# A change to a kernel

A Trainium2 kernel in raw Bass. Each change is traced through the code before it is run; then its result is given, and at the end why.

## The inputs

The reference program's inputs, by name, type and shape:

~~~text
x: float32 [8, 256, 512]
ctx_2048: float32 [8, 256, 512]
L0_xattn_Wq: float32 [512, 512]
L0_xattn_Wk: float32 [128, 512]
L0_xattn_Wv: float32 [128, 512]
L0_xattn_Wfc: float32 [512, 512]
L0_xattn_bfc: float32 [512]
L0_ffn_gate_weight: float32 [8, 512]
L0_ffn_gate_w: float32 [8, 352, 512]
L0_ffn_up_w: float32 [8, 352, 512]
L0_ffn_down_w: float32 [8, 512, 352]
L0_ffn_sh_gate_w: float32 [704, 512]
L0_ffn_sh_up_w: float32 [704, 512]
L0_ffn_sh_down_w: float32 [512, 704]
~~~

## The kernel

This version passes the check below. Parts that the changes do not touch are left out, as marked.

~~~python
from contextlib import ExitStack
import concourse.bass as bass
from concourse import mybir
F32 = mybir.dt.float32
BF16 = mybir.dt.bfloat16
I32 = mybir.dt.int32
F16 = mybir.dt.float16
ALU = mybir.AluOpType
ACT = mybir.ActivationFunctionType
AX = mybir.AxisListType
P = 128
D = 512
KD = D // P
BATCH, SEQ = 8, 256
T = BATCH * SEQ
TILES = T // P
HEADS, GROUPS, HD = 32, 8, 16
HPG = HEADS // GROUPS
SCALE = HD ** -0.5
EPS = 1e-5
NE, F = 8, 352
SH = 2
FT = [(0, 128), (128, 128), (256, 96)]
GU_W = KD * 2 * F
HALF = GU_W // 2
CUTS = 2 * (NE + SH)
# ... lines 27 to 32 left out
SLOTS = 2 * T // P + NE - 1
BLOCKS, BT = 4, 512
TPB = BT // P
# ... lines 36 to 40 left out
SIDES, SIDE = 2, P // 2
MG, HH, UB = 2, 2, BT // SEQ
UG = MG * UB
UNITS = BLOCKS * KD
NM = 2 * SIDES * MG * HH * UB
XT_BANKS = (6, 7, 1, 2)
Q_BANKS = ((1, 2, 3, 4),) * 3 + ((2, 3, 4, 2),)
# ... lines 48 to 51 left out
VW = 32
FREE = 16
HELD = 5
CUTS_P2 = CUTS - 2 * HELD
EARLY = TILES // 2
CUT_W = 8
PA, PB, PC = SH * EARLY, SLOTS, SH * (TILES - EARLY)
def build(nc, x, ctxT, wqT, wkvT, wfcT, bfc, gwT, wgu, wdn, out):
    def dram(name, shape, dt=F32):
# ... lines 61 to 67 stand in the diff
    xn2_dram = xn2_rows.rearrange("(t p) d -> t p d", p=P)
    xnT_dram = dram("xnT_dram", (TILES, P, 2 * D), F16)
    slot_y = dram("slot_y", (SLOTS * P, D))
    x_blocks = x.rearrange("(n a p) d -> n p a d", a=TPB, p=P)
# ... lines 72 to 74 left out
    with ExitStack() as ctx:
        def sb(name, shape, dt=F32):
            return ctx.enter_context(nc.sbuf_tensor("sb_" + name, shape, dt))
        def sem(name):
            return ctx.enter_context(nc.semaphore(name))
        psum = ctx.enter_context(nc.psum_tensor("psum", [P, 8 * 512], F32))
        bank = [psum[:, i * 512:(i + 1) * 512] for i in range(8)]
        weights = sb("weights", [P, (NE + SH) * (GU_W + DN_W)])
        GU0, DN0 = 0, NE * GU_W
        SHGU0 = NE * (GU_W + DN_W)
        SHDN0 = SHGU0 + SH * GU_W
        def words(at, n):
            return weights[:, at:at + n]
# ... lines 88 to 97 left out
        q_words, k_words, v_words, p_words = MG * HH * BT // 2, MG * BT // 2, TPB * GROUPS * VW, 2 * HPG * SEQ
        P3_0 = SHGU0 - (KD * D + 4 * D + D)
        at = 0
# ... lines 101 to 106 left out
        P1_0 = at
        assert at <= GU0 + HELD * GU_W
        at = DN0 + (NE - HELD) * DN_W
        KV_0 = at
# ... lines 111 to 120 left out
        at = P1_0
# ... lines 122 to 129 left out
        at += 3 * BT
        max_stage = [words(at + s * HALF, HALF) for s in range(4)]
        at += 4 * HALF
        assert at <= KV_0
        assert P1_0 + HALF <= GU0 + HELD * GU_W
# ... lines 135 to 147 stand in the diff
        rows = sb("rows", [P, 8 * D])
        def row(i):
            return rows[:, i * D:(i + 1) * D]
        ident = sb("ident", [P, P])
# ... lines 152 to 178 left out
        stats = sb("stats", [P, TPB, 6])
        y_scale = stats[:, 0, 0:4]
        mv = sb("mv", [P, TPB, 2])
        var_e = sb("var_e", [P, TPB])
        std = sb("std", [P, TPB])
# ... lines 184 to 195 stand in the diff
        kq_scale, kq_inv, exp_scale = small(112, 5), small(120, 5), small(128, BLOCKS)
        kq_row = [small(136 + s * P, P)[0:1] for s in range(2)]
        mvs = [mv[:], small(400, 2 * TPB).rearrange("p (a c) -> p a c", c=2)]
        rstds, warm = [rstd[:], small(408, TPB)], small(416, TPB)
# ... lines 200 to 205 left out
        res_in, x2_sb, xn2_sb = [row(0), row(1)], [row(2), row(3)], [row(4), row(5)]
        lnT = [row(6), row(7)]
        xb_sb = lnT
        ln16 = [zero_row[:].bitcast(F16), ln16_sb[:].bitcast(F16)]
# ... lines 210 to 216 stand in the diff
        gather_1, gather_2, res_out = [[words((TILES * j + q) * D, D) for q in range(TILES)] for j in range(3)]
        cmp_a = rows[:, 4 * D:6 * D]
        cmp_b = rows[:, 6 * D:8 * D]
# ... lines 220 to 236 left out
        cnt = sb("cnt", [P, 6, NE])
# ... lines 238 to 243 stand in the diff
        p1_i, p2_i = p_i[:, 0, :], p_i[:, 1, :]
        spare = ones[:]
        lane_iota, tok_id = spare[:, 0:P // 2].bitcast(F16), spare[:, P // 2:P // 2 + TILES]
# ... lines 247 to 274 left out
        wq_square, wq_high, wq_low = sem("wq_square"), sem("wq_high"), sem("wq_low")
        kq_max_done, kq_t, kq_all_done, kq_row_done, kq_tt, kq_read, kq_scaled = (
            sem("kq_max_done"), sem("kq_t"), sem("kq_all_done"), sem("kq_row_done"), sem("kq_tt"), sem("kq_read"), sem("kq_scaled"))
        parts_st = [sem(f"parts_st{b}") for b in range(3)]
# ... lines 279 to 293 stand in the diff
        lnt_ready, lnt_evac, gate_ready, gate_evac = sem("lnt_ready"), sem("lnt_evac"), sem("gate_ready"), sem("gate_evac")
# ... lines 295 to 298 left out
        half_max_done, w_max_done, w_max_t, w_max_b0, w_max_b, w_max_tt, scale_done = (
            sem("half_max_done"), sem("w_max_done"), sem("w_max_t"), sem("w_max_b0"), sem("w_max_b"), sem("w_max_tt"), sem("scale_done"))
# ... lines 301 to 323 left out
        GU_BANKS = [(0, 1), (2, 3)]
        Y_BANKS = [4, 5]
        last_hT = [bank[6 + a].bitcast(F16)[:, 0:FP].rearrange("p (j t) -> p j t", j=NF) for a in range(2)]
        XT_BANK, FIRST_ROWS = 7, 4
# ... lines 328 to 336 left out
        def _(sp):
# ... lines 338 to 381 left out
            def load_unit(n, m):
                for side in range(SIDES):
                    for i in range(len(PARTS_Q)):
                        at = SIDE * side + HD * i
                        sp.dma_start(
                            q_st[m][at:at + HD].rearrange("d g h t -> d (g h t)"),
                            q_parts[PARTS_Q[i], m, bass.ds(n, 1)]
                            .rearrange("o (d a x) t -> (o a) d (x t)", d=HD, a=SIDES)[side]).then_inc(st_ld[m], 16)
                        sp.dma_start(
                            k_st[m][at:at + HD].rearrange("d g t -> d (g t)"),
                            k_parts[PARTS_K[i], bass.ds(n, 1)]
                            .rearrange("o (d a x) t -> (o a) d (x t)", d=HD, a=KD)[m]).then_inc(st_ld[m], 16)
            first_units = {(1, 2): 0, (2, 1): 1, (2, 3): 2, (3, 2): 3}
            for n in range(BLOCKS):
# ... lines 396 to 399 left out
                for l in range(KQ):
# ... lines 401 to 403 left out
                    if (n, l) in first_units:
                        if n == 1:
                            for b in range(3):
                                sp.wait_ge(parts_st[b], FREE + 16 * len(range(b, KQ, 3)))
                            sp.wait_ge(kones, 2 * 4)
                        load_unit(0, first_units[n, l])
            for b in range(3):
                sp.wait_ge(parts_st[b], FREE + 16 * len(range(b, BLOCKS * KQ, 3)))
            sp.wait_ge(kq_ready, KQ * BLOCKS)
            def nm_rows(v):
                sp.wait_ge(nm_done, v + 1)
                for part in range(2):
# ... lines 416 to 425 stand in the diff
            sp.dma_start(gw_sb[:], gwT).then_inc(w_fc, 16)
            for u in range(1, UNITS - 3):
                nm_rows(u + 1)
# ... lines 429 to 436 stand in the diff
                if u + 2 < UNITS:
                    nm_rows(u + 2)
# ... lines 439 to 464 stand in the diff
                sp.wait_ge(ln16_done, t + 1)
                sp.dma_start(tile_of(xnT_dram, t), ln16[s]).then_inc(lnt_stored[s], 16)
            def store_x2(t, s):
                sp.wait_ge(x2_done, t + 1)
                sp.dma_start(tile_of(x2_dram, t), x2_sb[s]).then_inc(x2_stored[s], 16)
# ... lines 470 to 499 stand in the diff
            def h_rows(w):
# ... lines 501 to 509 left out
            for s in range(2):
                sp.wait_ge(lnt_stored[s], FREE + 16 * TILES // 2)
                sp.wait_ge(x2_stored[s], FREE + 16 * TILES // 2)
                sp.wait_ge(xn2_stored[s], FREE + 16 * TILES // 2)
# ... lines 514 to 617 left out
        def _(pool):
# ... lines 619 to 659 left out
            def scale_weights(c):
                stage, scale = scaled_weights(c)
                pool.wait_ge(gu_first, c + 1)
                nc.gpsimd.tensor_tensor(stage, stage, scale.broadcast_to([P, HALF]), ALU.mult).then_inc(gu_scaled, 1)
# ... lines 664 to 671 left out
            def cut_weights(c):
# ... lines 673 to 675 left out
                nc.gpsimd.tensor_tensor(high, stage, scale.broadcast_to([P, HALF]), ALU.mult).then_inc(gu_first, 1)
# ... lines 677 to 680 left out
            pool.wait_ge(kq_ready, KQ * BLOCKS)
            pool.wait_ge(scale_done, 1)
            for b in range(3):
                pool.wait_ge(parts_st[b], FREE + 16 * len(range(b, BLOCKS * KQ, 3)))
# ... lines 685 to 690 left out
            def add_bias(t):
                pool.wait_ge(xb_ld[t % 2], t // 2 * 16 + 16)
# ... lines 693 to 707 stand in the diff
                for j, raw in enumerate(pieces):
                    scaled = nc.gpsimd.tensor_tensor(raw, raw, dn_scale[:, e:e + 1].broadcast_to([P, n]), ALU.mult)
                scaled.then_inc(dn_scaled, 1)
                pool.wait_ge(dn_scaled, count)
                for j, raw in enumerate(pieces):
# ... lines 713 to 729 stand in the diff
                dn_second(NE + c, c + 1, [dn_raw((NE + c) % 3)])
# ... lines 731 to 735 left out
            def gather_slot(m):
                if m >= 2:
                    pool.wait_ge(xt_ready, m - 1)
                nc.gpsimd.indirect_dma_start(
                    out=slot_in[m % 2], out_offset=None, in_=xn2_rows,
                    in_offset=bass.IndirectOffsetOnAxis(ap=slot_tok[:, m:m + 1], axis=0)).then_inc(slot_ld[m % 2], 16)
            pool.wait_ge(toks_done, 1)
            for s in range(2):
                pool.wait_ge(xn2_stored[s], FREE + 16 * TILES // 2)
            for m in range(SLOTS):
                gather_slot(m)
            for s in range(2):
                pool.wait_ge(y_st[s], FREE + 16 * ((SLOTS + 1 - s) // 2))
            for q in range(2 * EARLY):
# ... lines 750 to 754 left out
                for to, idx in ((gather_1[q], p1_i), (gather_2[q], p2_i)):
                    nc.gpsimd.indirect_dma_start(
                        out=to, out_offset=None, in_=slot_y,
                        in_offset=bass.IndirectOffsetOnAxis(ap=idx[:, t:t + 1], axis=0)).then_inc(gat_ld[q % 4], 16)
        @block.scalar
        def _(act):
# ... lines 761 to 806 left out
            for n in range(BLOCKS):
# ... lines 808 to 829 left out
                for l in range(1, KQ):
# ... lines 831 to 833 left out
                        h += 1
# ... lines 835 to 845 stand in the diff
                    kt, pair = f // 2, f % 2
                    act.wait_ge(st_ready, G * FILLS + (f + 1))
                    if f == 0 and G >= 2:
# ... lines 849 to 860 stand in the diff
                nc.scalar.activation(ln16[s][:, 0:D], bank[4 + s][:], ACT.Copy, scale=X_SCALE)
                nc.scalar.copy(lnT[s], bank[4 + s][:]).then_inc(lnt_evac, 1)
            def gate_out(t, s):
                act.wait_ge(gate_ready, t + 1)
                nc.scalar.copy(logits[:, bass.ds(t, 1), :], bank[6 + s][:, 0:NE].unsqueeze(1)).then_inc(gate_evac, 1)
            def std2(t):
                act.wait_ge(var_done, t + (BLOCKS + 1))
# ... lines 868 to 876 stand in the diff
                    n = DN_W // len(pieces)
# ... lines 878 to 890 stand in the diff
                if t - 2 < 2 * HELD:
                    first_part(t - 2)
                if t == 2:
                    act.wait_ge(scale_done, 2)
# ... lines 895 to 971 left out
        def _(pe):
            def project_k(n):
# ... lines 974 to 976 left out
                for k in range(KD):
                    if n == 0:
                        pe.wait_ge(c_first[k], 32)
                    mm = nc.tensor.matmul(bank[0], wkv_sb[:, k, 0:P], cxT[n % 2][:, k, :], start=(k == 0), stop=(k == KD - 1))
                mm.then_inc(kq_ready, 1)
            def project_v(n, a):
                for k in range(KD):
                    mm = nc.tensor.matmul(bank[5][:, a * P:(a + 1) * P], cxT[n % 2][:, k, a * P:(a + 1) * P],
# ... lines 985 to 987 left out
            def project_q(n, m, between=None):
# ... lines 989 to 998 left out
                for k in range(KD):
                    for i, (xp, wp) in enumerate(((0, 0), (0, 1), (1, 0))):
                        mm = nc.tensor.matmul(bank[Q_BANKS[n][m]], wq16[:, wp, k, m * P:(m + 1) * P], xnT[n % 2][:, xp, k, :],
# ... lines 1002 to 1011 left out
            def max_fill(v, s, j, qt, banks=(0, 2)):
# ... lines 1013 to 1016 left out
                for side in reversed(range(SIDES)):
                    for h in range(HH):
                        lo, hi = SIDE * side, SIDE * side + STACK
                        mm = nc.tensor.matmul(bank[banks[qt] + side][:, h * SEQ:(h + 1) * SEQ],
# ... lines 1021 to 1029 left out
            def x_transpose(n, a):
# ... lines 1031 to 1036 left out
                for k in range(KD):
                    tr = nc.tensor.transpose(bank[XT_BANKS[a]][:, k * P:(k + 1) * P],
                                             x_in[n % 3][:, a, k * P:(k + 1) * P], ident[:])
                tr.then_inc(xT_ready, 1)
            for n in range(BLOCKS):
                last = n == BLOCKS - 1
# ... lines 1043 to 1071 left out
                pe.wait_ge(xT_free, (n + 1) * TPB)
# ... lines 1073 to 1079 left out
            def score_fill(G, f):
                u, j = G // UG, G % UG
                s, g, b, kt, side = u % 4, j // UB, j % UB, f // 2, f % 2
# ... lines 1083 to 1085 left out
                nc.tensor.matmul(bank[4 + side].rearrange("p (h t) -> p h t", h=HH),
                                 k_st[s][lo:hi, g, b * SEQ + kt * P:b * SEQ + (kt + 1) * P],
                                 q_st[s][lo:hi, g, :, b * SEQ:(b + 1) * SEQ], start=True, stop=True,
                                 tile_position=(lo, 0)).then_inc(st_ready, 1)
            def pv_part(G, kt):
# ... lines 1091 to 1118 stand in the diff
            pe.wait_ge(rest_done, KQ * BLOCKS + 4)
            pe.wait_ge(v_free, BLOCKS + 1)
# ... lines 1121 to 1123 left out
            for G in range(UNITS * UG):
# ... lines 1125 to 1130 left out
                    max_fill(u + 2, (u + 2) % 4, j, 0)
# ... lines 1132 to 1139 stand in the diff
                    score_fill(G + 1, 0)
                if has_max:
                    if G == 0:
                        pe.wait_ge(rest_done, KQ * (BLOCKS + 1))
                    max_fill(u + 2, (u + 2) % 4, j, 1)
# ... lines 1145 to 1152 stand in the diff
                    pe.wait_ge(w_max_done, 1)
                    pe.wait_ge(nm_done, 2)
                    nc.tensor.transpose(bank[7][0:NE + SH, 0:P], w_max[:], ident[:]).then_inc(w_max_t, 1)
                if G == 2:
                    pe.wait_ge(w_max_b, 1)
                    nc.tensor.transpose(bank[7][:, P:P + NE + SH], w_max_first,
# ... lines 1159 to 1180 stand in the diff
                pe.wait_ge(ln2_done, t + 1)
                if not (isinstance(t, int) and t < 2):
                    pe.wait_ge(ln16_done, t - 1)
                for k in range(KD):
                    tr = nc.tensor.transpose(bank[4 + s][:, k * P:(k + 1) * P], xn2_sb[s][:, k * P:(k + 1) * P],
                                             ident[:])
                tr.then_inc(lnt_ready, 1)
            def gate(t, s):
                pe.wait_ge(lnt_evac, t + 1)
                if not (isinstance(t, int) and t < 2):
                    pe.wait_ge(gate_evac, t - 1)
                for k in range(KD):
# ... lines 1193 to 1202 stand in the diff
                else:
                    pe.wait_ge(w_max_b, 2)
                    nc.tensor.transpose(bank[5][:, P:P + NE + SH], w_max_rows,
                                        ident[0:NE + SH, 0:NE + SH]).then_inc(w_max_tt, 1)
            for t in range(2, 4):
# ... lines 1208 to 1228 stand in the diff
                    pe.wait_ge(h_cut, w - 1)
                for which, ready in ((0, g_ready), (1, u_ready)):
                    for k in range(KD):
                        for n, (xp, wp) in enumerate(((0, 0), (0, 1), (1, 0))):
                            mm = nc.tensor.matmul(bank[GU_BANKS[par][which]][:, 0:F],
                                                  x_T[:, xp * D + k * P:xp * D + (k + 1) * P], gu(wp, k, which),
                                                  start=(k == 0 and n == 0), stop=(k == KD - 1 and n == 2))
                    mm.then_inc(ready, 1)
            def down(w, par, n, dn):
# ... lines 1238 to 1240 left out
                for j in range(NF):
                    for n, (hp, wp) in enumerate(((0, 0), (0, 1), (1, 0))):
                        mm = nc.tensor.matmul(bank[Y_BANKS[par]][:], hT[par][:, hp, j, :], dn(wp, j),
                                              start=(j == 0 and n == 0), stop=(j == NF - 1 and n == 2))
                mm.then_inc(dn_done, 1)
# ... lines 1246 to 1255 left out
            def routed_dn(m):
                off = pe.value_load(dn_off[0:1, bass.ds(m, 1)], min_val=0, max_val=(NE - 1) * 2 * DN_W)
                return lambda part, j: weights16[:, bass.ds(off + (2 * DN0 + part * DN_W + j * D), D)]
            def early_up(t, s, n, c):
                if c == 0:
                    pe.wait_ge(sx_ld[s], n * 16 + (16 + MAX_SEEN))
# ... lines 1262 to 1268 stand in the diff
            early_up(0, 0, 0, 0)
            gate(TILES - 2, 0)
            pe.wait_ge(x2_done, TILES)
            ln_transpose(TILES - 1, 1)
# ... lines 1273 to 1285 left out
            def fill_table():
                pe.wait_ge(hot_ready, 1)
                for n in range(2 * TILES):
                    mm = nc.tensor.matmul(bank[XT_BANK][:, 2 * P:2 * P + SLOTS], lane_hot[:, n, :],
                                          block_tok[n // TILES][:, n % TILES, :], start=(n == 0), stop=(n == 2 * TILES - 1))
                mm.then_inc(table_ready, 1)
# ... lines 1292 to 1305 left out
            def slot_transpose(m, s, n):
# ... lines 1307 to 1309 left out
                for k in range(KD):
                    tr = nc.tensor.transpose(bank[XT_BANK][:, k * P:(k + 1) * P], slot_in[s][:, k * P:(k + 1) * P],
# ... lines 1312 to 1366 left out
            for a in range(2):
                for j in range(NF):
                    tr = nc.tensor.transpose(last_hT[a][:, j, :], h16[0][:, a, j * P:(j + 1) * P], ident16)
# ... lines 1370 to 1373 left out
            for j in range(NF):
                for n, (hp, wp) in enumerate(((0, 0), (0, 1), (1, 0))):
                    mm = nc.tensor.matmul(bank[Y_BANKS[0]][:], hT[0][:, hp, j, :], shared_dn(1)(wp, j),
# ... lines 1377 to 1379 left out
        def _(dve):
# ... lines 1381 to 1407 left out
            def norm_block(n):
# ... lines 1409 to 1414 left out
                for a in range(TPB):
                    st = nc.vector.bn_aggr(mean_var[:, a, :], stats[:, a, :])
# ... lines 1417 to 1484 left out
            for n in range(BLOCKS):
# ... lines 1486 to 1527 left out
                        norm_block(3)
# ... lines 1529 to 1546 stand in the diff
                                        apply_absolute_value=True).then_inc(dn_max_done, 1)
            assert CUTS == KQ * BLOCKS
            link = chain(links)
            def expert_scales():
# ... lines 1551 to 1555 left out
                nc.vector.tensor_scalar(w_inv_i[:], w_exp[:], float((TOP_EXP + 10) << 23), None,
                                        ALU.subtract).then_inc(scale_done, 1)
            for G in range(UNITS * UG):
                u, j = G // UG, G % UG
                has_max, has_next = u + 2 < UNITS, u + 1 < UNITS
                if not has_max:
                    dn_abs_max((u - UNITS + 2) * UG + j)
                if has_max:
# ... lines 1564 to 1571 stand in the diff
                                            ALU.max).then_inc(w_max_done, 1)
# ... lines 1573 to 1575 left out
                    nc.vector.tensor_copy(w_max_first, w_max_all[:].broadcast_to([NE + SH, P])).then_inc(w_max_b, 1)
                if has_max:
                    reduce(u + 2, u % 2, j, 1)
                if G == 2:
# ... lines 1580 to 1586 stand in the diff
                nc.vector.scalar_tensor_tensor(ln16[s][:, D:2 * D], bank[4 + s], X_SCALE, ln16[s][:, 0:D],
                                               ALU.mult, ALU.subtract).then_inc(ln16_done, 1)
            def residual_norm(t, s, n):
                link = chain(t * LN2_STEPS + links)
# ... lines 1591 to 1596 stand in the diff
                link(nc.vector.bn_aggr(mv[:, 0, :], stats[:, 0, :]))
                nc.vector.tensor_scalar(var_e[:, 0:1], mv[:, 0, 1:2], EPS, None, ALU.add).then_inc(var_done, 1)
                if not (isinstance(t, int) and t < 2):
                    cut_rows(t - 2, s)
                dve.wait_ge(std_done, t + (BLOCKS + 1))
                newton(link, 1, rstd[:, 0:1])
                dve.wait_ge(xn2_stored[s], n * 16 + FREE)
                nc.vector.tensor_scalar(xn2_sb[s], x2_sb[s], mv[:, 0, 0:1], rstd[:, 0:1],
                                        ALU.subtract, ALU.mult).then_inc(ln2_done, 1)
            def down_scales(link):
# ... lines 1607 to 1610 left out
                nc.vector.tensor_scalar(dn_inv_i[:], dn_exp[:], float(TOP_EXP << 23), None,
                                        ALU.subtract).then_inc(scale_done, 1)
# ... lines 1613 to 1617 left out
            nc.vector.tensor_copy(w_max_rows, dn_max_all[:].broadcast_to([NE + SH, P])).then_inc(w_max_b, 1)
# ... lines 1619 to 1622 left out
            def second_part(h):
                dve.wait_ge(gu_first, CUTS_P2 + h + 1)
                high, low = cut_place(h)
                nc.vector.scalar_tensor_tensor(low, stage_p3[h % 3], w_scale[:, h // 2:h // 2 + 1], high,
# ... lines 1627 to 1632 stand in the diff
            link = route_link = chain(links + LN2_STEPS * TILES)
            def bc(ap, axis, n):
                shape = list(ap.shape)
                return ap.unsqueeze(axis).broadcast_to(shape[:axis] + [n] + shape[axis:])
# ... lines 1637 to 1641 left out
            def hidden_factor(w, par):
# ... lines 1643 to 1646 left out
                nc.vector.reciprocal(h_root[:, par:par + 1], h_scale[:, par:par + 1]).then_inc(h_rooted, 1)
# ... lines 1648 to 1705 left out
            def running_sums():
# ... lines 1707 to 1710 left out
                src, dst, d = run_a, run_b, 1
                while d < TILES:
                    nc.vector.tensor_copy(dst[:, 0:d, :], src[:, 0:d, :])
                    link(nc.vector.tensor_tensor(dst[:, d:, :], src[:, d:, :], src[:, 0:TILES - d, :], ALU.add))
                    src, dst, d = dst, src, 2 * d
# ... lines 1716 to 2068 left out
~~~

## The check

Each version is built for the chip and then run in the instruction-level simulator with its race detector on. The run must end, and the outputs must be finite and agree with the reference within bounds. A version can fail by a data race, a semaphore race, a deadlock, NaN or inf, wrong values, a read of memory that it has not written, or a refusal by the build. The simulator fills memory that was never written with NaN and refuses most reads of bytes that still belong to an earlier tile.

## Change 1, to the kernel above

~~~diff
--- before.py
+++ after.py
@@ -61,7 +61,10 @@
         return nc.dram_tensor(name, shape, dt, kind="Internal").ap()
     q_parts = dram("q_parts", (2, KD, BLOCKS, P, BT), F16)
     k_parts = dram("k_parts", (2, BLOCKS, P, BT), F16)
-    attn_dram = dram("attn_dram", (TILES, P, D))
+    o_parts = dram("o_parts", (BLOCKS, KD, P, BT))
+    o_sums = dram("o_sums", (BLOCKS, KD, MG * HPG, BT))
+    o_recs = dram("o_recs", (BLOCKS, KD, MG * HPG, BT))
+    attnT_dram = dram("attnT_dram", (TILES, P, KD, P))
     xb_dram = dram("xb_dram", (TILES, P, D))
     x2_dram = dram("x2_dram", (TILES, P, D))
     xn2_rows = dram("xn2_rows", (T, D))
@@ -135,13 +138,19 @@
         stage_p2 = [words(P1_0, HALF), words(P3_0 + KD * D, HALF)]
         stage_p3 = [words(KV_0 + s * HALF, HALF) for s in range(2)] + [words(DN0 + DN_W, HALF)]
         assert KV_0 + 2 * HALF <= P3_0
+        assert KV_0 + 4 * k_words + 2 * D <= P3_0
+        V_LAST = P1_0 - v_words
+        assert V_LAST >= GU0 + (HELD - 1) * GU_W and P1_0 + 2 * D <= GU0 + HELD * GU_W and v_words == 2 * D
+        chunk_at = [KV_0 + 4 * k_words, P1_0, V_LAST]
+        chunk_raw, chunk_rec = [words(at, D) for at in chunk_at], [words(at + D, D) for at in chunk_at]
+        def chunk_set(i):
+            return 0 if i < 6 else 1 if i < 3 * KD else 1 + i % 2
         at = P3_0
         wfc_sb = words(at, KD * D).rearrange("p (k n) -> p k n", k=KD)
         at += KD * D
-        a_in = [words(at + s * D, D) for s in range(2)]
-        at += 2 * D
-        oT = [words(at + s * D, D).rearrange("p (k t) -> p k t", k=KD) for s in range(2)]
-        at += 2 * D
+        oT = [words(at + s * D, D).rearrange("p (k t) -> p k t", k=KD) for s in range(TPB)]
+        oT_rows = [words(at + s * D, D) for s in range(TPB)]
+        at += TPB * D
         bfc_sb = words(at, D)
         at += D
         assert at == SHGU0
@@ -184,12 +193,10 @@
         rs_a = sb("rs_a", [P, TPB])
         rs_b = sb("rs_b", [P, TPB])
         rstd = sb("rstd", [P, TPB])
-        attn_u = [row(i).rearrange("p (a n) -> p a n", a=TPB) for i in range(2)]
-        o_raw = [rows[:, at:at + SEQ] for at in (2 * D, 2 * D + SEQ, 5 * D, 5 * D + SEQ)]
+        o_st = [rows[:, 2 * D * s:2 * D * (s + 1)].rearrange("p (g t) -> p g t", g=MG) for s in range(2)]
         def small(at, n):
-            return rows[:, 3 * D + at:3 * D + at + n]
+            return rows[:, 5 * D + at:5 * D + at + n]
         mx = [small(s * NM, NM) for s in range(2)]
-        o_rec = small(2 * NM, TPB * HPG).rearrange("p (a h) -> p a h", a=TPB)
         kq_max, kq_top = small(80, 5), small(96, 5)
         kq_all = [small(88 + s, 1)[0:1] for s in range(2)]
         kq_exp, kq_scale_i, kq_inv_i = small(104, 5).bitcast(I32), small(112, 5).bitcast(I32), small(120, 5).bitcast(I32)
@@ -210,7 +217,7 @@
         w_max_rows = row(6)[0:NE + SH, 0:P]
         tok_in, xT, mid, late = [row(0), row(1)], [row(2), row(3)], [row(4), row(5)], [row(6), row(7)]
         slot_in = late
-        first_xT = [a.bitcast(F16) for a in a_in]
+        first_xT = [a.bitcast(F16) for a in oT_rows[0:2]]
         xT = [x.bitcast(F16) for x in xT]
         late_xT = [x.bitcast(F16) for x in tok_in]
         x16 = late_xT
@@ -238,6 +245,7 @@
         slot_e = sb("slot_e", [P, 1, SLOTS + 1])
         run_c = t_tile[:, 3, :]
         tile_cmp = sb("tile_cmp", [P, (SLOTS + 1) * NE])
+        sum_sb = tile_cmp[:, P:2 * P]
         w1 = sb("w1", [P, TILES])
         w2 = sb("w2", [P, TILES])
         p_i = sb("p_i", [P, 2, TILES], I32)
@@ -279,15 +287,16 @@
         st_ld = [sem(f"st_ld{s}") for s in range(4)]
         kones, v_ones = sem("kones"), sem("v_ones")
         max_ready, max_done, mxt_ready = sem("max_ready"), sem("max_done"), sem("mxt_ready")
-        ot_ready = sem("ot_ready")
         nm_first, nm_done, rec_done = sem("nm_first"), sem("nm_done"), sem("rec_done")
         nm_in = [sem(f"nm_in{s}") for s in range(4)]
         st_ready, exp_done, pv_ready, pv_evac = sem("st_ready"), sem("exp_done"), sem("pv_ready"), sem("pv_evac")
-        attn_done = sem("attn_done")
+        sum_ld, rec_st, chunk_ld, chunk_st = sem("sum_ld"), sem("rec_st"), sem("chunk_ld"), sem("chunk_st")
+        chunk_done, CHUNK_SEEN = wq_low, KD
+        O_ST = 16 * (HPG + 1)
         attn_st = [sem(f"attn_st{s}") for s in range(2)]
-        a_ld = [sem(f"a_ld{s}") for s in range(2)]
+        a_ld, A_SEEN = (kq_t, kq_all_done, kq_row_done, kq_tt), BLOCKS + 1
         r_ld = [sem(f"r_ld{s}") for s in range(2)]
-        ota_ready, ota_evac, fc_ready, xb_done = sem("ota_ready"), sem("ota_evac"), sem("fc_ready"), sem("xb_done")
+        fc_ready, xb_done = sem("fc_ready"), sem("xb_done")
         xb_ld = [sem(f"xb_ld{s}") for s in range(2)]
         xb_st = [sem(f"xb_st{s}") for s in range(2)]
         x2_done, ln2_done = sem("x2_done"), sem("ln2_done")
@@ -416,10 +425,13 @@
                     sp.dma_start(q_st[v % 4][STACK + part:STACK + part + SIDE + 1:SIDE].rearrange("a g h t -> a (g h t)"),
                                  nm[v % 2][:, part, :]).then_inc(nm_in[v % 4], 16)
             def store_attn(u):
-                sp.wait_ge(attn_done, UG * (u + 1))
-                n, m = u // KD, u % KD
-                sp.dma_start(attn_dram[n * TPB:(n + 1) * TPB, :, m * P:(m + 1) * P].rearrange("a p c -> p a c"),
-                             attn_u[u % 2]).then_inc(attn_st[u % 2], 16)
+                sp.wait_ge(pv_evac, MG * (u + 1))
+                n, m, st = u // KD, u % KD, o_st[u % 2]
+                sp.dma_start(o_sums[n, m].rearrange("(g c) t -> c g t", c=HPG),
+                             st[HD:HD + VW * (HPG - 1) + 1:VW]).then_inc(attn_st[u % 2], 16)
+                for c in range(HPG):
+                    sp.dma_start(o_parts[n, m].rearrange("(g c d) t -> c d g t", g=MG, c=HPG)[c],
+                                 st[VW * c:VW * c + HD]).then_inc(attn_st[u % 2], 16)
             nm_rows(1)
             sp.dma_start(wfc_sb, wfcT).then_inc(w_fc, 16)
             sp.dma_start(bfc_sb, bfc.partition_broadcast(P)).then_inc(w_fc, 16)
@@ -429,8 +441,11 @@
                 sp.wait_ge(pv_ready, u * UG)
                 load_unit((u + 3) // KD, (u + 3) % KD)
                 store_attn(u - 1)
-            def load_attn(b, s):
-                sp.dma_start(a_in[s], attn_dram[bass.ds(b * 2 + s, 1)].rearrange("o p d -> (o p) d")).then_inc(a_ld[s], 16)
+            def load_attn(t):
+                if t >= TPB:
+                    sp.wait_ge(fc_ready, t - TPB + 1)
+                sp.wait_ge(chunk_st, 16 * KD * (t // TPB + 1))
+                sp.dma_start(oT_rows[t % TPB], attnT_dram[t].rearrange("p k t -> p (k t)")).then_inc(a_ld[t % TPB], 16)
             def load_res_rows(b, s):
                 sp.dma_start(res_in[s], xb_dram[bass.ds(b * 2 + s, 1)].rearrange("o p d -> (o p) d")).then_inc(r_ld[s], 16)
             for u in range(12, 16):
@@ -439,26 +454,20 @@
                 for i in {12: (0, 1, 2), 13: (3, 4), 14: (6, 7, 8)}.get(u, ()):
                     load_ring(i)
                 if u == 15:
-                    sp.wait_ge(attn_st[0], FREE + 16 * BATCH)
+                    sp.wait_ge(attn_st[0], FREE + O_ST * UNITS // 2)
                     for s in range(2):
                         sp.wait_ge(xb_st[s], 16 * TILES // 2)
-                    load_res_rows(0, 0)
+                    for s in range(2):
+                        load_res_rows(0, s)
                 store_attn(u)
                 if u == 13:
-                    for s in range(2):
-                        sp.wait_ge(attn_st[s], FREE + 16 * 2)
                     sp.wait_ge(gu_cut, CUTS_P2)
-                    for s in range(2):
-                        load_attn(0, s)
+                    for t in range(TPB):
+                        load_attn(t)
                 if u == 13:
                     load_ring(5)
                 if u == 14:
                     load_ring(9)
-            sp.wait_ge(attn_st[1], FREE + 16 * 2)
-            sp.wait_ge(ota_ready, 1)
-            load_attn(1, 0)
-            sp.wait_ge(attn_st[1], FREE + 16 * BATCH)
-            load_res_rows(0, 1)
             def tile_of(dram_tiles, t):
                 return dram_tiles[bass.ds(t, 1)].rearrange("o p d -> (o p) d")
             def store_lnT(t, s):
@@ -470,30 +479,18 @@
             def store_xn2(t, s):
                 sp.wait_ge(ln2_done, t + 1)
                 sp.dma_start(tile_of(xn2_dram, t), xn2_sb[s]).then_inc(xn2_stored[s], 16)
-            for t in range(2):
-                sp.wait_ge(ota_ready, t + 2)
-                load_attn((t + 3) // 2, (t + 3) % 2)
-                store_x2(t, t)
-                load_res_rows(1, t)
-                store_xn2(t, t)
-            def token_tile(i, s, more=True):
-                if more:
-                    sp.wait_ge(ota_ready, i * 2 + (s + 2))
-                    load_attn(i + (1 + s), 1 - s)
-                store_lnT(i * 2 + s - 2, s)
-                store_x2(i * 2 + s, s)
-                load_res_rows(i + 1, s)
-                store_xn2(i * 2 + s, s)
-            LAST_PAIR = TILES // 2 - 2
-            with sp.Fori(1, LAST_PAIR) as i:
-                for s in range(2):
-                    token_tile(i, s)
-            token_tile(LAST_PAIR, 0)
-            token_tile(LAST_PAIR, 1, more=False)
+            for t in range(TILES - 2):
+                if t + TPB < TILES:
+                    load_attn(t + TPB)
+                if t >= 2:
+                    store_lnT(t - 2, t % 2)
+                store_x2(t, t % 2)
+                load_res_rows(t // 2 + 1, t % 2)
+                store_xn2(t, t % 2)
             for t in range(TILES - 2, TILES):
                 store_lnT(t - 2, t % 2)
                 store_x2(t, t % 2)
-                sp.wait_ge(ota_ready, t + 1)
+                sp.wait_ge(fc_ready, t - 1)
                 sp.wait_ge(lnt_stored[t % 2], FREE + 16)
                 sp.dma_start(first_xT[t % 2], xnT_dram[t % 2]).then_inc(sx_ld[t % 2], 16)
                 store_xn2(t, t % 2)
@@ -693,15 +690,50 @@
                 nc.gpsimd.tensor_tensor(xb_sb[t % 2], xb_sb[t % 2], bfc_sb, ALU.add).then_inc(xb_done, 1)
                 pool.wait_ge(xb_done, t + 1)
                 nc.gpsimd.dma_start(xb_dram[t], xb_sb[t % 2]).then_inc(xb_st[t % 2], 16)
+            def load_sums(n):
+                for s in range(2):
+                    pool.wait_ge(attn_st[s], FREE + O_ST * KD // 2 * (n + 1))
+                nc.gpsimd.dma_start(sum_sb, o_sums[n].rearrange("m h (q t) -> (m h q) t", t=P)).then_inc(sum_ld, 16)
+            def store_recs(n):
+                pool.wait_ge(rec_done, n + 1)
+                nc.gpsimd.dma_start(o_recs[n].rearrange("m h (q t) -> (m h q) t", t=P), sum_sb).then_inc(rec_st, 16)
+            def load_chunk(i):
+                n, m, s = i // KD, i % KD, chunk_set(i)
+                pool.wait_ge(rec_st, 16 * (n + 1))
+                if i > 0:
+                    last = i - 1 if chunk_set(i - 1) == s else i - 2
+                    pool.wait_ge(chunk_st, 16 * (last + 1))
+                nc.gpsimd.dma_start(chunk_raw[s], o_parts[n, m]).then_inc(chunk_ld, 16)
+                nc.gpsimd.dma_start(chunk_rec[s],
+                                    o_recs[n, m].unsqueeze(1).broadcast_to([MG * HPG, HD, BT])).then_inc(chunk_ld, 16)
+            def scale_chunk(i, loaded):
+                n, m, s = i // KD, i % KD, chunk_set(i)
+                pool.wait_ge(chunk_ld, 32 * loaded)
+                nc.gpsimd.tensor_tensor(chunk_raw[s], chunk_raw[s], chunk_rec[s], ALU.mult).then_inc(chunk_done, 1)
+                pool.wait_ge(chunk_done, CHUNK_SEEN + i + 1)
+                nc.gpsimd.dma_start(attnT_dram[n * TPB:(n + 1) * TPB, :, m, :].rearrange("a p t -> p a t"),
+                                    chunk_raw[s].rearrange("p (a t) -> p a t", a=TPB)).then_inc(chunk_st, 16)
             pool.wait_ge(w_fc, 48)
             load_x(0)
             for t in range(TILES):
                 if t < CUTS_P2:
                     pool.wait_ge(nm_done, t + 3)
+                i = t - TPB - 1
+                if i >= 0:
+                    load_chunk(i)
+                if t % TPB == 0 and t > 0:
+                    load_sums(t // TPB - 1)
+                if t < CUTS_P2:
                     cut_weights(t)
                 if t + 1 < TILES:
                     load_x(t + 1)
                 add_bias(t)
+                if i >= 0:
+                    scale_chunk(i, i + 1)
+                if t % TPB == 0 and t > 0:
+                    store_recs(t // TPB - 1)
+            load_chunk(3 * KD - 1)
+            scale_chunk(3 * KD - 1, 3 * KD)
             def dn_second(e, count, pieces):
                 pool.wait_ge(dn_high, count)
                 n = DN_W // len(pieces)
@@ -713,17 +745,31 @@
                     part = nc.gpsimd.tensor_tensor(dn_place(e, 1)[:, j * n:(j + 1) * n], raw,
                                                    dn_place(e, 0)[:, j * n:(j + 1) * n], ALU.subtract)
                 part.then_inc(dn_cut, 1)
-            pool.wait_ge(attn_done, UNITS * UG)
+            pool.wait_ge(pv_evac, UNITS * MG)
+            load_sums(BLOCKS - 1)
             pool.wait_ge(dn_max_done, NE + SH)
             for h in range(3):
                 load_held(h)
+            store_recs(BLOCKS - 1)
+            last = (BLOCKS - 1) * KD
             for c in range(CUTS_P2, CUTS):
                 h = c - CUTS_P2
+                if h == 0:
+                    for i in range(last, last + 2):
+                        load_chunk(i)
                 if h % 2 == 0:
                     scale_weights(c)
                     second_part(c)
                 else:
                     pool.wait_ge(gu_cut_v, h // 2 + 1)
+                if h == 1:
+                    for i in range(last, last + 2):
+                        scale_chunk(i, last + 2)
+                    for i in range(last + 2, last + 4):
+                        load_chunk(i)
+                if h == 3:
+                    for i in range(last + 2, last + 4):
+                        scale_chunk(i, last + 4)
                 if h + 3 < 2 * HELD:
                     load_held(h + 3)
             for c in range(SH):
@@ -835,11 +881,11 @@
                     if n == 1 and l == 2:
                         std_block(3)
                         nc.scalar.activation(warm, ident[:, 0:TPB], ACT.Exp)
-            def attn_out(G):
-                act.wait_ge(pv_ready, G + 1)
-                if G >= 4:
-                    act.wait_ge(ot_ready, G // 2 - 1)
-                nc.scalar.copy(o_raw[G % 4], bank[6][:, 0:SEQ]).then_inc(pv_evac, 1)
+            def attn_out(p):
+                u, g = p // MG, p % MG
+                act.wait_ge(pv_ready, UB * (p + 1))
+                act.wait_ge(attn_st[u % 2], FREE + O_ST * (u // 2))
+                nc.scalar.copy(o_st[u % 2][:, g, :], bank[6]).then_inc(pv_evac, 1)
             for G in range(UNITS * UG):
                 n = G // (UG * KD)
                 for f in range(FILLS):
@@ -849,12 +895,9 @@
                         act.wait_ge(pv_ready, G - 1)
                     nc.scalar.activation(probs[G % 2][:, kt, pair * 512:(pair + 1) * 512], bank[4 + f % 2], ACT.Exp,
                                          scale=exp_scale[:, n:n + 1]).then_inc(exp_done, 1)
-                if G > 0:
-                    attn_out(G - 1)
-            attn_out(UNITS * UG - 1)
-            def ot_evac(t, s):
-                act.wait_ge(ota_ready, t + 1)
-                nc.scalar.copy(oT[s], bank[s][:].rearrange("p (k t) -> p k t", k=KD)).then_inc(ota_evac, 1)
+                if G > 0 and G % UB == 0:
+                    attn_out(G // UB - 1)
+            attn_out(UNITS * MG - 1)
             def lnt_out(t, s, stored):
                 act.wait_ge(lnt_ready, t + 1)
                 act.wait_ge(lnt_stored[s], stored * 16 + FREE)
@@ -868,9 +911,7 @@
                 nc.scalar.activation(std[:, 0:1], var_e[:, 0:1], ACT.Sqrt).then_inc(std_done, 1)
             for s in range(2):
                 act.wait_ge(xb_st[s], 16 * TILES // 2)
-            ot_evac(0, 0)
             for t in range(2):
-                ot_evac(t + 1, (t + 1) % 2)
                 std2(t)
             def dn_first(e, pieces):
                 for j, raw in enumerate(pieces):
@@ -878,13 +919,13 @@
                     part = nc.scalar.activation(dn_place(e, 0)[:, j * n:(j + 1) * n], raw, ACT.Copy, scale=dn_scale[:, e:e + 1])
                 part.then_inc(dn_high, 1)
             def first_part(h):
+                if h >= 2 * (HELD - 1):
+                    act.wait_ge(chunk_st, 16 * UNITS)
                 act.wait_ge(gu_ld[h % 3], (16 * CUTS_P2 // 2 if h % 3 < 2 else 0) + h // 3 * 16 + 16)
                 nc.scalar.activation(cut_place(h)[0], stage_p3[h % 3], ACT.Copy,
                                      scale=w_scale[:, h // 2:h // 2 + 1]).then_inc(gu_first, 1)
             for t in range(2, TILES):
                 lnt_out(t - 2, t % 2, t // 2 - 1)
-                if t + 1 < TILES:
-                    ot_evac(t + 1, (t + 1) % 2)
                 std2(t)
                 if t >= 3:
                     gate_out(t - 3, (t - 3) % 2)
@@ -1091,28 +1132,15 @@
                 u, j = G // UG, G % UG
                 g, b = j // UB, j % UB
                 pe.wait_ge(exp_done, G * FILLS + 2 * kt + 2)
-                if kt == 0 and G > 0:
-                    pe.wait_ge(pv_evac, G)
+                if kt == 0 and G > 0 and b == 0:
+                    pe.wait_ge(pv_evac, G // UB)
                 v_now = v_res[u // KD][:, b * UB + kt, MG * (u % KD) + g, :]
                 for c in range(HPG):
-                    mm = nc.tensor.matmul(bank[6][VW * c:VW * (c + 1), 0:SEQ], v_now,
+                    mm = nc.tensor.matmul(bank[6][VW * c:VW * (c + 1), b * SEQ:(b + 1) * SEQ], v_now,
                                           probs[G % 2][:, kt, c * SEQ:(c + 1) * SEQ],
                                           start=(kt == 0), stop=(kt == 1), tile_position=(0, VW * c))
                 if kt == 1:
                     mm.then_inc(pv_ready, 1)
-            def pair_transpose(G):
-                pe.wait_ge(pv_evac, G + 2)
-                if G == 0:
-                    pe.wait_ge(scale_done, 1)
-                else:
-                    pe.wait_ge(attn_done, G)
-                if G % UG == 2:
-                    pe.wait_ge(nm_done, min(G // UG + 3, UNITS))
-                for b in range(UB):
-                    for qt in range(2):
-                        tr = nc.tensor.transpose(bank[7][:, (2 * b + qt) * P:(2 * b + qt + 1) * P],
-                                                 o_raw[(G + b) % 4][:, qt * P:(qt + 1) * P], ident[:])
-                tr.then_inc(ot_ready, 1)
             pe.wait_ge(rest_done, KQ * BLOCKS + 1)
             unit_ready(2, 2, 0)
             max_fill(2, 2, 0, 0)
@@ -1132,8 +1160,6 @@
                 score_fill(G, 3)
                 if G > 0:
                     pv_part(G - 1, 1)
-                if j % 2 == 1 and G > 2:
-                    pair_transpose(G - 3)
                 if G + 1 < UNITS * UG:
                     if j == UG - 1:
                         pe.wait_ge(nm_in[(u + 1) % 4], (u + 1) // 4 * 32 + 32 + NM_SEEN[(u + 1) % 4])
@@ -1145,8 +1171,9 @@
                 if G + 1 < UNITS * UG:
                     score_fill(G + 1, 1)
                 if j == 0 and has_next:
-                    if G > 0:
-                        pe.wait_ge(attn_done, G - 2)
+                    pe.wait_ge(nm_done, u + 1)
+                    if G == UG:
+                        pe.wait_ge(scale_done, 1)
                     max_transpose(u + 1, (u + 1) % 2, 7)
                 pv_part(G, 0)
                 if G == 1:
@@ -1159,22 +1186,14 @@
                                         ident[0:NE + SH, 0:NE + SH]).then_inc(w_max_tt, 1)
             LAST = UNITS * UG - 1
             pv_part(LAST, 1)
-            pair_transpose(LAST - 1)
-            pe.wait_ge(attn_done, LAST + 1)
+            pe.wait_ge(max_done, UNITS * 2 * UG)
             pe.wait_ge(w_fc, 48)
-            def ot_transpose(t, s, n):
-                pe.wait_ge(a_ld[s], n * 16 + 16)
-                if not (isinstance(t, int) and t < 2):
-                    pe.wait_ge(ota_evac, t - 1)
-                for k in range(KD):
-                    tr = nc.tensor.transpose(bank[s][:, k * P:(k + 1) * P], a_in[s][:, k * P:(k + 1) * P], ident[:])
-                tr.then_inc(ota_ready, 1)
-            def out_project(t, s):
-                pe.wait_ge(ota_evac, t + 1)
+            def out_project(t, r, n):
+                pe.wait_ge(a_ld[r], n * 16 + (16 + A_SEEN))
                 if not (isinstance(t, int) and t < 2):
                     pe.wait_ge(x2_done, t - 1)
                 for k in range(KD):
-                    mm = nc.tensor.matmul(bank[2 + s][:], oT[s][:, k, :], wfc_sb[:, k, :],
+                    mm = nc.tensor.matmul(bank[2 + r % 2][:], oT[r][:, k, :], wfc_sb[:, k, :],
                                           start=(k == 0), stop=(k == KD - 1))
                 mm.then_inc(fc_ready, 1)
             def ln_transpose(t, s):
@@ -1193,10 +1212,8 @@
                     mm = nc.tensor.matmul(bank[6 + s][:, 0:NE], lnT[s][:, k * P:(k + 1) * P], gw_sb[:, k, :],
                                           start=(k == 0), stop=(k == KD - 1))
                 mm.then_inc(gate_ready, 1)
-            ot_transpose(0, 0, 0)
             for t in range(2):
-                ot_transpose(t + 1, (t + 1) % 2, (t + 1) // 2)
-                out_project(t, t)
+                out_project(t, t, 0)
                 if t == 0:
                     pe.wait_ge(dn_max_done, NE + SH)
                     nc.tensor.transpose(bank[5][0:NE + SH, 0:P], dn_max[:], ident[:]).then_inc(w_max_t, 1)
@@ -1208,21 +1225,17 @@
                 if t == 3:
                     pe.wait_ge(scale_done, 2)
                 ln_transpose(t - 2, t % 2)
-                ot_transpose(t + 1, (t + 1) % 2, (t + 1) // 2)
-                out_project(t, t % 2)
+                out_project(t, t, 0)
                 if t == 3:
                     gate(0, 0)
-            with pe.Fori(2, TILES // 2 - 1) as i:
-                for s in range(2):
-                    ln_transpose(i * 2 + s - 2, s)
-                    ot_transpose(i * 2 + (s + 1), 1 - s, i + (s + 1) // 2)
-                    out_project(i * 2 + s, s)
-                    gate(i * 2 + s - 3, 1 - s)
-            for t in range(TILES - 2, TILES):
+            with pe.Fori(1, BLOCKS - 1) as i:
+                for r in range(TPB):
+                    ln_transpose(i * TPB + r - 2, r % 2)
+                    out_project(i * TPB + r, r, i)
+                    gate(i * TPB + r - 3, (r + 1) % 2)
+            for t in range(TILES - TPB, TILES):
                 ln_transpose(t - 2, t % 2)
-                if t + 1 < TILES:
-                    ot_transpose(t + 1, (t + 1) % 2, (t + 1) // 2)
-                out_project(t, t % 2)
+                out_project(t, t % TPB, BLOCKS - 1)
                 gate(t - 3, (t - 3) % 2)
             def gate_up(w, par, x_T, gu):
                 if not (isinstance(w, int) and w < 2):
@@ -1262,7 +1275,6 @@
                 gate_up(t * 2 + c, c, first_xT[s] if isinstance(t, int) and t < 2 else xT[s], shared_gu(c))
             def early_down(t, c):
                 down(t * 2 + c, c, t, shared_dn(c))
-            pe.wait_ge(ota_evac, TILES)
             pe.wait_ge(gu_cut, CUTS_P2)
             gate(TILES - 3, 1)
             ln_transpose(TILES - 2, 0)
@@ -1529,18 +1541,9 @@
                 if v >= 0:
                     cut_rest(n, KQ - 1)
             links = first_link.count[0]
-            def normalise(G):
-                u, g = G // UG, G % UG // UB
-                dve.wait_ge(ot_ready, G // 2 + 1)
-                if g == 0:
-                    dve.wait_ge(attn_st[u % 2], u // 2 * 16 + FREE)
-                src = bank[7].rearrange("p (a h c) -> p a h c", a=TPB, c=VW)
-                nc.vector.reciprocal(o_rec, src[:, :, :, HD]).then_inc(rec_done, 1)
-                dve.wait_ge(rec_done, G // 2 + 1)
-                nc.vector.tensor_tensor(
-                    attn_u[u % 2][:, :, g * HPG * HD:(g + 1) * HPG * HD].rearrange("p a (h d) -> p a h d", d=HD),
-                    src[:, :, :, 0:HD], o_rec.unsqueeze(3).broadcast_to([P, TPB, HPG, HD]),
-                    ALU.mult).then_inc(attn_done, UB)
+            def sum_recs(n):
+                dve.wait_ge(sum_ld, 16 * (n + 1))
+                nc.vector.reciprocal(sum_sb, sum_sb).then_inc(rec_done, 1)
             def dn_abs_max(i):
                 dve.wait_ge(ring_ld[i % 3], 16 * (i // 3 + 1))
                 nc.vector.tensor_reduce(dn_max[:, i:i + 1], dn_raw(i % 3), AX.X, ALU.max,
@@ -1564,8 +1567,8 @@
                     reduce(u + 2, u % 2, j, 0)
                 if j == 0 and has_next:
                     neg_max_part(u + 1, (u + 1) % 2)
-                if j % 2 == 1 and G > 2:
-                    normalise(G - 3)
+                if j == UG - 1 and u % KD == 1 and u > 1:
+                    sum_recs(u // KD - 1)
                 if G == 1:
                     dve.wait_ge(half_max_done, CUTS)
                     nc.vector.tensor_reduce(w_max[:], half_max[:].rearrange("p (e h) -> p e h", h=2), AX.X,
@@ -1580,7 +1583,6 @@
                     expert_scales()
             links += link.count[0]
             dn_abs_max(2 * UG)
-            normalise(UNITS * UG - 2)
             dn_abs_max(2 * UG + 1)
             def cut_rows(t, s):
                 dve.wait_ge(lnt_evac, t + 1)
@@ -1591,6 +1593,9 @@
                 dve.wait_ge(fc_ready, t + 1)
                 dve.wait_ge(r_ld[s], n * 16 + 16)
                 dve.wait_ge(x2_stored[s], n * 16 + FREE)
+                if t == 0:
+                    dve.wait_ge(attn_st[1], FREE + O_ST * UNITS // 2)
+                    dve.wait_ge(pv_evac, UNITS * MG)
                 nc.vector.tensor_tensor(x2_sb[s], bank[2 + s][:], res_in[s], ALU.add).then_inc(x2_done, 1)
                 dve.wait_ge(x2_done, t + 1)
                 link(nc.vector.bn_stats(stats[:, 0, :], x2_sb[s]))
@@ -1627,6 +1632,8 @@
                                                ALU.mult, ALU.subtract).then_inc(gu_cut_v, 1)
             for t in range(2, TILES):
                 residual_norm(t, t % 2, t // 2)
+                if t == 2:
+                    sum_recs(BLOCKS - 1)
                 if t % 2 == 1 and t < 2 * HELD + 2:
                     second_part(t - 2)
             cut_rows(TILES - 2, 0)
~~~

### Trace

1. The diff, in order.
- DRAM: `attn_dram` goes; `o_parts`, `o_sums`, `o_recs`, `attnT_dram` come.
- SBUF words: chunk sets at `KV_0 + 4 * k_words`, `P1_0`, `V_LAST`; `oT` grows to four slots and `a_in` goes.
- `rows`: `o_st[0]` takes rows 0-1, `o_st[1]` rows 2-3; `small` moves from row 3 to row 5.
- `first_xT` is on `oT_rows[0:2]`; `sum_sb` is a slice of `tile_cmp`.
- Semaphores: `sum_ld`, `rec_st`, `chunk_ld`, `chunk_st`; `chunk_done` reuses `wq_low`, `a_ld` reuses four `kq_*`.
- SP: `store_attn` makes five DMAs; `load_attn` reads `attnT_dram`.
- Pool: sums, reciprocals and 16 chunks.
- ACT evacuates all of bank 6 per pair; PE loses `pair_transpose` and `ot_transpose`; DVE loses `normalise` and gains `sum_recs`.

2. Shapes. P = 128, BT = 512, KD = 4, MG = 2, HPG = 4, HD = 16. `o_parts[n, m]` has 2*4*16 = 128 rows, and `[c]` gives (16, 2, 512), as does `st[VW*c:VW*c+HD]`. `o_sums[n]` as `(m h q) t` is 4*8*4 = 128 rows by 128, matching `sum_sb`. Columns 128 to 256 lie inside `tile_cmp` (40*8 = 320). The `chunk_rec` source is (8, 16, 512) against a 128x512 destination: equal elements in matching order. The builder's rule on rank is not printed, so nothing rests on it.

3. Bank 6. G even writes columns 0-255, G odd 256-511. Does `start=True` at b = 1 spoil b = 0? The Trainium skill's PSUM page says such a start clears bits of the bank and quadrant, not data. `pv_part(G-1, 1)` ends before `pv_part(G, 0)`, so no open group is cut. At G = 2, `pv_evac >= 1` holds the overwrite until pair 0 is copied; at G = 62, `pv_evac >= 31`. ACT waits `pv_ready >= UB * (p + 1)`. Ordered both ways.

4. `o_st` reuse and `attn_st`. Each unit adds O_ST = 80. ACT waits `FREE + O_ST * (u // 2)`: u = 0 needs FREE, u = 4 needs FREE+160, u = 14 needs FREE+560. Could unit 4's stores meet Pool's `load_sums(0)` wait for FREE+160 in place of unit 2's? Unit 4's copy starts only after 160 has been reached, so its store cannot lend increments early. The same holds for n = 1, 2 and 3 (320, 480, 640).

5. Rows reused afterwards. `load_res_rows(0, s)` writes rows 0-1 after `attn_st[0] >= FREE + 640`, which is all eight even units. `x2_sb` on rows 2-3 waits `attn_st[1] >= FREE + 640`. `xn2_sb[1]` on row 5 covers `exp_scale`; the t = 0 wait `pv_evac >= 32` puts it after every exponential.

6. Deadlock around the reciprocals. DVE calls `sum_recs(1)` at u = 9, j = 3 and needs `sum_ld >= 32`. Pool reaches `load_sums(1)` at t = 8 after `nm_done >= 11`; `neg_max_part(10)` comes at u = 9, j = 0, earlier in DVE's order. For n = 0, t = 4 needs `nm_done >= 7`, met at u = 5, j = 0. For n = 2, t = 12 comes after cut 9 (`nm_done >= 12`, u = 10), before u = 13. No cycle shows. SP at u = 13 needs `chunk_st >= 64`, from chunk 3 at t = 8: reachable.

7. Tail progress. `load_attn(12)` needs `chunk_st >= 256`. Pool scales chunks 14 and 15 at h = 3, after `gu_cut_v >= 2`, which DVE gives at t = 5. Tiles up to t = 7 need only chunks 0-7. `first_part(8)` at t = 10 waits `chunk_st >= 256` as well. No cycle there.

8. `sum_sb` reuse. `load_sums(1)` overwrites what `store_recs(0)` reads; `load_chunk(0)` at t = 5 has already waited `rec_st >= 16`. For n = 2, chunk 7 waited for 32; for n = 3, chunk 11 waited for 48.

9. Memory of the chunks. Set 0 ends at `KV_0` + 3072 = `P3_0`, as asserted. Set 1 lies on `stage_p2[0]`; chunk 6 is loaded at t = 11, after Pool's cuts. Set 2 lies on the V words and is loaded after `pv_evac >= 32`. `first_xT[0]` waits `fc_ready >= 13`, which covers tile 12, the last reader of that slot; `first_xT[1]` waits 14, covering tile 13.

10. `chunk_st`: which increments meet each wait in `load_chunk`? Sets are 0 for chunks 0-5, 1 for 6-11, then 1, 2, 1, 2 for 12-15.
- Chunks 1-5 and 7-12 wait 16*i, the total issued: exact.
- Chunk 6: `last = 4`, a wait for 80 with store 5 issued too. `load_chunk(5)` had already waited for 80 before store 5 existed: safe.
- Chunk 13: `last = 11`, 192, already reached by chunk 12's wait.
- Chunk 14: `chunk_set(13)` is 2, so `last = 12` and the wait is 208.

11. What has Pool issued by chunk 14? At h = 1 it runs `scale_chunk(12, 14)` and `scale_chunk(13, 14)`. Each waits `chunk_ld >= 448` and `chunk_done`, then starts a store with `.then_inc(chunk_st, 16)`. Neither waits on `chunk_st`. Stores 12 and 13 are therefore both in flight, lifting the count from 192 towards 224. `load_chunk(14)` waits for 208.

12. Could queue order close it? The Trainium skill's DMA page says a transfer's increments come from 16 engines that finish independently, that two in-flight DMAs sharing a semaphore can fill each other's count, and that completion is not ordered across engines. Eight increments from each store would pass 208 while store 12 still reads `chunk_raw[1]`. `rec_st >= 64` was met earlier and does not help. The question stays open: no line closes it.

13. The remaining waits. Chunk 15 waits 224, the full total. `load_attn` waits 64, 128 and 192, each already demanded before the next block's first chunk. `chunk_ld` waits cover both loads of a pair. Only chunk 14 is loose.

14. Weighing. The loose wait is in the program on every schedule: the semaphore race is at the wait itself. Deadlock and shapes closed as far as printed lines show. The expected failure is a semaphore race at `load_chunk(14)`; what could spare it is a detector that takes one queue's increments as ordered.

Verdict before the run: it fails with a semaphore race (chance of passing: 24 in 100).

### Result

The version failed with a semaphore race.

~~~text
SemaphoreRace: Pool (I-1593) waits for semaphore $181 chunk_st >= 208, which can be met by Pool (I-1586) (incremented it to 208) and also by Pool (I-1590) (incremented it to 224): on hardware the wait may pass after either.
~~~

## Trying a fix

Steps 10, 11 and 13 found this: Pool's wait `chunk_st >= 208` is `load_chunk(14)`, and (I-1586) and (I-1590) are stores 12 and 13. The wait must ask for 224, everything issued, so `last` has to be 13 for chunk 14; no other printed wait has this slip.

~~~diff
--- before.py
+++ after.py
@@ -702,5 +702,5 @@
                 pool.wait_ge(rec_st, 16 * (n + 1))
                 if i > 0:
-                    last = i - 1 if chunk_set(i - 1) == s else i - 2
+                    last = i - 2 if i > 3 * KD and i % 2 == 1 else i - 1
                     pool.wait_ge(chunk_st, 16 * (last + 1))
                 nc.gpsimd.dma_start(chunk_raw[s], o_parts[n, m]).then_inc(chunk_ld, 16)
~~~

Chunk 14 now waits for 224, with stores 0 to 13 issued. Chunks 13 and 15 keep 192 and 224, because their partners 12 and 14 are loaded but not yet stored. Chunk 6 moves from 80 to 96, also the issued total. Every added wait names a store that Pool has already issued, so no cycle arises. The main risk is a second fault behind this one, in left-out uses of row 5 or the reused semaphores. Chance of passing: 77 in 100.

The patched version passed the check.

The run confirms that waiting for all 14 issued stores clears the race; the patched version was not run on a chip. The patch cures the fault. It gives up the overlap of chunk 14's load with store 13, and, where no fault was, that of chunk 6's load with store 5, which reads another set. One semaphore per chunk set would be another mend; `load_attn` and `first_part` also wait on `chunk_st`, so their waits would have to change with those of `load_chunk`.

## Why change 1 failed

The rule is that a count shared by two DMAs in flight proves neither of them finished until it reaches the total of both. The Trainium skill's DMA page gives the reason: the engines of a DMA finish independently.

Before the change, `normalise` waited for `attn_st[u % 2]` before it wrote `attn_u[u % 2]`, so each of those semaphores had one store in flight at a time.

By that page the awaited count may come while store 12 still reads `chunk_raw[1]`.

The trace in hindsight. The forecast was right. Steps 10 to 12 decided it. Recounted, chunk 6's old wait of 80 was already safe through `load_chunk(5)`, since store 5 is issued after that load's wait for the same count; chunk 13's 192 was safe through chunk 12.

Step 8 holds when recounted: at t = 12 `load_chunk(7)` runs before `load_sums(2)`, and chunk 7 has n = 1, so its wait of 32 covers `store_recs(1)`.

The result settles step 14's doubt: the checker does not take the increments of these two DMAs from one queue as ordered. The patched version's pass shows no other fault that the check catches, so the closings on deadlock and on the DMA shapes held in the simulator.

To carry over. When DMAs share one counting semaphore, check that each wait asks for the total of all of them that may have been issued by then, not for the count up to the one whose buffer is reused. A smaller count is safe only if the DMAs it leaves out are ordered after the increments it counts, as when an earlier wait had already reached that count before they were issued.
